# A change to a kernel

A Trainium2 kernel in raw Bass. Each change is traced through the code before it is run; then its result is given, and at the end why.

## The inputs

From the reference program:

~~~python
kernel_name = 'mk_pixart_seq_d2_seqx_r4_3214d6'
~~~

The reference program's inputs, by name, type and shape:

~~~text
x: float32 [32, 128, 256]
cond_1024: float32 [32, 256]
ctx_1024: float32 [32, 128, 256]
mask_BxS2_bf0: bool [32, 128]
L0_xcond_ada_w: float32 [256, 1536]
L0_xcond_ada_b: float32 [1536]
L0_xcond_qkv_w: float32 [256, 768]
L0_xcond_qkv_b: float32 [768]
L0_xcond_sa_proj_w: float32 [256, 256]
L0_xcond_sa_proj_b: float32 [256]
L0_xcond_q_w: float32 [256, 256]
L0_xcond_q_b: float32 [256]
L0_xcond_kv_w: float32 [256, 512]
L0_xcond_kv_b: float32 [512]
L0_xcond_ca_proj_w: float32 [256, 256]
L0_xcond_ca_proj_b: float32 [256]
L0_xcond_fc1_w: float32 [256, 1024]
L0_xcond_fc1_b: float32 [1024]
L0_xcond_fc2_w: float32 [1024, 256]
L0_xcond_fc2_b: float32 [256]
L1_xcond_ln1_w: float32 [512, 256]
L1_xcond_ln1_b: float32 [512]
L1_xcond_ln2_w: float32 [512, 256]
L1_xcond_ln2_b: float32 [512]
L1_xcond_ln3_w: float32 [512, 256]
L1_xcond_ln3_b: float32 [512]
L1_xcond_qkv_w: float32 [768, 256]
L1_xcond_sa_out_w: float32 [256, 256]
L1_xcond_q_w: float32 [256, 256]
L1_xcond_k_w: float32 [256, 256]
L1_xcond_v_w: float32 [256, 256]
L1_xcond_ca_out_w: float32 [256, 256]
L1_xcond_ffn_w1: float32 [1024, 256]
L1_xcond_ffn_b1: float32 [1024]
L1_xcond_ffn_w2: float32 [256, 1024]
L1_xcond_ffn_b2: float32 [256]
~~~

## The kernel

This version passes the check below. Parts that the changes do not touch are left out, as marked.

~~~python
from contextlib import ExitStack
import numpy as np
import concourse.bass as bass
from concourse import mybir
F32 = mybir.dt.float32
F32R = mybir.dt.float32r
BF16 = mybir.dt.bfloat16
U8 = mybir.dt.uint8
U32 = mybir.dt.uint32
ALU = mybir.AluOpType
ACT = mybir.ActivationFunctionType
AX = mybir.AxisListType
P = 128
B, N, D, H = 32, 128, 256, 16
HD = D // H
DF = 4 * D
CT = D // P
FT = DF // P
GB = 4
NG = B // GB
GN = GB * N
LAYERS = 2
EPS = (1e-6, 1e-5)
SCALE = HD ** -0.5
MASKED = -1e30
COPIES = 4
QUADS = 4
STEPS = GB * QUADS
SELF, CROSS = 0, 1
W_QKV = 0
W_SA = W_QKV + CT * 3 * D
W_Q = W_SA + CT * D
W_KV = W_Q + CT * D
W_CA = W_KV + CT * 2 * D
W_F1 = W_CA + CT * D
W_F2 = W_F1 + CT * DF
W_ALL = W_F2 + FT * D
CHUNK = W_ALL // 4
RING = 4
P_PROJ = RING
FIRST = {("k", 0, 0): 2, ("q", 0, 0): 3, ("v", 0, 0): 0, ("v", 0, 1): 1}
HALF = GN // 2
HIDDEN = 2 * FT
MLP_RING = 3
HID_SLOTS = 4
AT_TURN = 2
AT_RDEN, AT_MIX, AT_SCALE, AT_PROJ, AT_STATS, AT_Z, AT_LNT = 4, 6, 7, 9, 10, 11, 12
CROSS_FROM = 21
AT_MASK = 10
LAST_STEP = CROSS_FROM + QUADS * (GB - 1) + AT_LNT
SIDE = {1: (("k", 0, 1), P_PROJ), 3: (("q", 0, 1), P_PROJ), 15: (("k", 1, 0), P_PROJ),
        17: (("v", 1, 1), 1), 18: (("q", 1, 0), 0), 19: (("k", 1, 1), 2), 20: (("v", 1, 0), 3),
        26: (("q", 1, 1), P_PROJ)}
LOW, HIGH = range(0, 2), range(2, COPIES)
UNITS = list(FIRST) + [unit for unit, _ in SIDE.values()]
IN_BANK = [[u for u, r in list(FIRST.items()) + list(SIDE.values()) if r == bank] for bank in range(RING + 1)]
MOVED = [len(units) + len(range(r, HIDDEN, MLP_RING)) * (r < MLP_RING)
         for r, units in enumerate(IN_BANK)]
ROPED = [u for u in UNITS if u[0] != "v"]
SWAP_LAG = 1
SUM_AT = {7: ("q", 0, 1), 20: ("q", 1, 0), 28: ("q", 1, 1)}
MASK_AT = {6: ("k", 0, 1), 19: ("k", 1, 0), 24: ("k", 1, 1)}
AT_CTX = 6
SIDE_STEPS = sorted(SIDE)
def mlp_order(half):
    u = [("up", f) for f in range(HID_SLOTS)]
    for f in range(FT):
        u.append(("down", f))
        if f + HID_SLOTS < FT:
            u.append(("up", f + HID_SLOTS))
    return [(kind, FT * half + f) for kind, f in u]
FIRST_HALF, _rest = {}, mlp_order(0)
for _step, _n in zip(range(CROSS_FROM + 17, LAST_STEP + 1), (2, 2, 2, 1, 2, 2, 2, 3)):
    FIRST_HALF[_step], _rest = _rest[:_n], _rest[_n:]
assert not _rest
def batch_at(step, lag):
    for s, start in ((SELF, 0), (CROSS, CROSS_FROM)):
        b, r = divmod(step - start - lag, QUADS)
        if r == 0 and 0 <= b < GB:
            yield s, b
def roped_at(step, lag):
    return [SIDE[t][0] for t in (step - lag,) if t in SIDE and SIDE[t][0] in ROPED]
def quad_at(step, lag):
    for s, start in ((SELF, 0), (CROSS, CROSS_FROM)):
        if 0 <= step - start - lag < STEPS:
            yield s, step - start - lag
def build_blocks(nc, a, x_mid, gates_dram, out):
    ctx = ExitStack()
    with ctx:
        def sb(name, shape, dt=F32):
            return ctx.enter_context(nc.sbuf_tensor(name, shape, dt))
        def bank(name):
            return ctx.enter_context(nc.psum_tensor(name, [P, 512], F32))
        def sem(name):
            return ctx.enter_context(nc.semaphore(name))
# ... lines 96 to 140 left out
        probs_t = sb("probs_t", [P, 2, QUADS, 4, N])
        heads = sb("heads", [P, 2, CT, N])
        heads_hi = sb("heads_hi", [P, 2, CT, N], F32R)
        heads_lo = sb("heads_lo", [P, 2, CT, N], F32R)
        delta = sb("delta", [P, 2, D])
        gate_bias = raw[0:B, 0, :].rearrange("b (g c) -> b g c", g=2)
        gate_rows = raw[0:B, 1, :].rearrange("b (g c) -> b g c", g=2)
        hid = raw[:, :, 0:HALF]
        hid_hi = sb("hid_hi", [P, HID_SLOTS, HALF], F32R)
        hid_lo = sb("hid_lo", [P, HID_SLOTS, HALF], F32R)
        stage = probs_t[:, :, :, :, :].rearrange("p a q s n -> p (a q s n)")
        ring = [bank(f"ring{r}") for r in range(RING)]
# ... lines 153 to 166 left out
        w_lo_made = sem("w_lo_made")
        stored = sem("stored")
        x_loaded = sem("x_loaded")
        ctx_loaded = sem("ctx_loaded")
# ... lines 171 to 206 left out
        rden_moved = sem("rden_moved")
        heads_scaled = sem("heads_scaled")
        heads_hi_made = sem("heads_hi_made")
        heads_lo_made = sem("heads_lo_made")
        projected = sem("projected")
        hid_used = sem("hid_used")
        fc2_full = sem("fc2_full")
        y_moved = sem("y_moved")
        gated = sem("gated")
        x_updated = sem("x_updated")
        hid_hi_made = sem("hid_hi_made")
        hid_lo_made = sem("hid_lo_made")
        GATE_STORES = 1
        CONST_LOADS = 13
        def moved_by(eng, it, unit):
            bank, = (r for r, units in enumerate(IN_BANK) if unit in units)
            eng.wait_ge(moved[bank], it * MOVED[bank] + IN_BANK[bank].index(unit) + 1)
        def up_moved(eng, it, u):
            r = u % MLP_RING
            eng.wait_ge(moved[r], it * MOVED[r] + len(IN_BANK[r]) + u // MLP_RING + 1)
        def y_out(eng, it, j):
            eng.wait_ge(y_moved, it * 12 + 1 + j + 1)
        def x_ready(eng, layer, g, j):
            if layer == 0:
                eng.wait_ge(x_updated, g * 12 + j + 1)
            elif j < 8:
                y_out(eng, g + NG, j)
            else:
                eng.wait_ge(x_updated, g * 4 + 12 * NG + j - 8 + 1)
        block = ctx.enter_context(nc.Block())
        @block.sync
        def _(sp):
# ... lines 239 to 257 left out
            def load_weights(layer):
                for c, parts in enumerate(WEIGHTS[layer]):
                    n = 4 * layer + c
                    if n >= 2 and c >= 2:
                        sp.wait_ge(w_hi_made, n - 1)
                        sp.wait_ge(w_lo_made, n - 1)
                    for name, col, kt, width in parts:
                        at = col - c * CHUNK + (c % 2) * CHUNK
                        dst = stage[:, at:at + kt * width].rearrange("p (t n) -> p t n", t=kt)
                        sp.dma_start(dst, a[name].rearrange("(t p) n -> p t n", p=P)).then_inc(w_loaded[c % 2], 16)
            sp.wait_ge(mod_full, 2)
            load_weights(0)
            sp.wait_ge(y_moved, 1)
            sp.dma_start(gates_dram, gate_rows).then_inc(stored, 16)
            sp.wait_ge(stored, 16)
            def side(i):
                sp.dma_start(gate_now[:].rearrange("p b g c -> p (b g c)"),
                             gates_dram[bass.ds(i * GB, GB)].rearrange("b g c -> (b g c)")
                             .partition_broadcast(P)).then_inc(side_loaded, 16)
                sp.dma_start(mask_u8[:].bitcast(U32), a["mask"][bass.ds(i * (GN // 4), GN // 4)].partition_broadcast(P)).then_inc(side_loaded, 16)
            def load_ctx(i):
                sp.dma_start(ctxt[:], a["ctxT"][:, bass.ds(i * GN, GN)].rearrange("(t p) n -> p t n", p=P))\
                  .then_inc(ctx_loaded, 16)
            def load_x(src, i):
                sp.dma_start(x_new[:], src[bass.ds(i * GN, GN), :].rearrange("(b p) c -> p b c", p=P))\
                  .then_inc(x_loaded, 16)
            def store_x(dst, layer, i):
                x_ready(sp, layer, i, 11)
                sp.dma_start(dst[bass.ds(i * GN, GN), :].rearrange("(b p) c -> p b c", p=P), x[:]).then_inc(stored, 16)
            side(0)
            with sp.Fori(0, NG - 1) as i:
# ... lines 289 to 297 left out
            x_ready(sp, 0, NG - 1, 3)
            sp.wait_ge(stored, 16 * (GATE_STORES + NG - 1))
            load_x(x_mid, 0)
            sp.wait_ge(mixed, NG * 8)
            load_weights(1)
            x_ready(sp, 0, NG - 1, 11)
            store_x(x_mid, 0, NG - 1)
            sp.wait_ge(stored, 16 * (GATE_STORES + NG))
            with sp.Fori(0, NG - 1) as i:
                sp.wait_ge(ctx_lo_made, i + NG + 1)
# ... lines 308 to 313 left out
            store_x(out, 1, NG - 1)
            sp.wait_ge(stored, 16 * (GATE_STORES + LAYERS * NG))
            sp.wait_ge(x_loaded, 16 * (LAYERS * NG + 1))
        @block.tensor
        def _(pe):
            def product(dst, lhs, rhs, first, last):
                pe.matmul(dst, lhs[1], rhs[0], start=first, stop=False)
                pe.matmul(dst, lhs[0], rhs[1], start=False, stop=False)
                return pe.matmul(dst, lhs[0], rhs[0], start=False, stop=last)
            def w(col, kt, stride, lo, width):
                c = col + kt * stride + lo
                return w_hi[:, c:c + width], w_lo[:, c:c + width]
            def turn_z(it, k, b):
                pe.wait_ge(z_made, it * 12 + 4 * k + b + 1)
                if k > 0:
                    p_ln_free(it, z=True, n=4 * k + b)
                elif not (isinstance(it, int) and b == 0):
                    pe.wait_ge(ln_moved, it * 12 + b)
                for c in range(CT):
                    mm = pe.transpose(p_ln[:, c * P:(c + 1) * P], z[:, b, c * P:(c + 1) * P], ident[:])
                mm.then_inc(z_turned, 1)
# ... lines 335 to 357 left out
            def side_unit(it, step):
                unit, r = SIDE[step]
                if step == SIDE_STEPS[0]:
                    y_out(pe, it - 1, 11)
                elif r == P_PROJ:
                    p_proj_free(it, step)
                elif r < 2:
                    pe.wait_ge(exps_made, it * 32 + max(g for g in range(STEPS) if g % 3 == r) + 1)
                else:
                    pe.wait_ge(probs_moved, it * 32 + STEPS - 3 + r)
                make_unit(it, unit, p_proj if r == P_PROJ else ring[r]).then_inc(side_full, 1)
            def p_ln_free(it, z, n):
                uses = sorted([((CROSS_FROM if j >= 4 else 0) + QUADS * (j % 4) + AT_MIX, 0, j) for j in range(8)]
                              + [((CROSS_FROM if j >= 8 else 0) + QUADS * (j % 4) + AT_LNT, 1, j) for j in range(4, 12)])
                at = [u[1:] for u in uses].index((int(z), n))
                if at == 0:
                    pe.wait_ge(ln_moved, it * 12 + 4)
                elif uses[at - 1][1]:
                    pe.wait_ge(ln_moved, it * 12 + uses[at - 1][2] + 1)
                else:
                    pe.wait_ge(rden_moved, it * 8 + uses[at - 1][2] + 1)
            def p_proj_free(it, step, projection=False):
                sides = [t for t in SIDE_STEPS if SIDE[t][1] == P_PROJ]
                uses = sorted([(t, 1, n) for n, t in enumerate(sides)]
                              + [((CROSS_FROM if j >= 4 else 0) + QUADS * (j % 4) + AT_PROJ, 0, j) for j in range(8)])
                at = [n for n, (t, side, _) in enumerate(uses) if t == step and side == (not projection)][0]
                _, side, n = uses[at - 1]
                if side:
                    moved_by(pe, it, SIDE[sides[n]][0])
                else:
                    y_out(pe, it, n)
            def scores(it, layer, s, g):
# ... lines 390 to 399 left out
                G = s * STEPS + g
# ... lines 401 to 419 left out
            def turn_probs(it, s, g):
                pe.wait_ge(exps_made, it * 32 + s * STEPS + g + 1)
                if g < 2:
                    moved_by(pe, it, IN_BANK[2 + g][-s])
                if g >= 2 or s == CROSS:
                    pe.wait_ge(probs_moved, it * 32 + s * STEPS + g - 1)
                for h in range(4):
                    mm = pe.transpose(ring[2 + g % 2][:, h * N:(h + 1) * N], probs[:, (s * STEPS + g) % 3, h, :], ident[:])
                mm.then_inc(probs_turned, 1)
            def mix_values(it, s, b):
                pe.wait_ge(probs_moved, it * 32 + s * STEPS + QUADS * b + QUADS)
                moved_by(pe, it, ("v", s, b // 2))
                if 4 * s + b >= 1:
                    pe.wait_ge(heads_scaled, it * 8 + 4 * s + b)
                dst = mix
                for t in range(CT):
# ... lines 436 to 442 left out
            def turn_rden(it, s, b):
                pe.wait_ge(rden_spread, it * 8 + 4 * s + b + 1)
                p_ln_free(it, z=False, n=4 * s + b)
                for t in range(CT):
                    mm = pe.transpose(p_ln[:, t * P:(t + 1) * P], rden_wide[:, t * P:(t + 1) * P], ident[:])
                mm.then_inc(rden_turned, 1)
            def project(it, s, b):
                j = 4 * s + b
                pe.wait_ge(heads_hi_made, it * 8 + j + 1)
                pe.wait_ge(heads_lo_made, it * 8 + j + 1)
                p_proj_free(it, (CROSS_FROM if s else 0) + QUADS * b + AT_PROJ, projection=True)
                for t in range(CT):
                    mm = product(p_proj[:, 0:D], (heads_hi[:, b % 2, t, :], heads_lo[:, b % 2, t, :]),
                                 w(W_SA if s == SELF else W_CA, t, D, 0, D), t == 0, t == CT - 1)
                mm.then_inc(projected, 1)
            def up(it, u):
                if u == 2:
                    pe.wait_ge(probs_moved, it * 32 + 32)
# ... lines 461 to 471 left out
            def down(it, u):
                half, f = divmod(u, FT)
                pe.wait_ge(hid_hi_made, it * HIDDEN + u + 1)
                pe.wait_ge(hid_lo_made, it * HIDDEN + u + 1)
                if f == 0 and half == 0:
                    pe.wait_ge(probs_moved, it * 32 + 32)
                elif f == 0:
                    pe.wait_ge(heads_scaled, it * 8 + 8)
                    y_out(pe, it, 7)
                slot = u % HID_SLOTS
                for k in range(2):
                    mm = product(y_mlp[2 * half + k][:, 0:D],
                                 (hid_hi[:, slot, k * N:(k + 1) * N], hid_lo[:, slot, k * N:(k + 1) * N]),
                                 w(W_F2, f, D, 0, D), f == 0, f == FT - 1)
                    if f == FT - 1 and k == 0:
# ... lines 487 to 491 left out
            def mlp(it, kind, u):
                (up if kind == "up" else down)(it, u)
            def attention(it, layer):
                for step in range(LAST_STEP + 1):
                    for s, g in quad_at(step, 0):
                        scores(it, layer, s, g)
                    for s, g in quad_at(step, AT_TURN):
                        turn_probs(it, s, g)
                    for s, b in batch_at(step, AT_MIX):
                        turn_rden(it, s, b)
                        mix_values(it, s, b)
                    for s, b in batch_at(step, AT_PROJ):
                        project(it, s, b)
                    for s, b in batch_at(step, AT_LNT):
                        turn_z(it, s + 1, b)
                    if step in SIDE:
                        side_unit(it, step)
                    for unit in FIRST_HALF.get(step, ()):
                        mlp(it, *unit)
            pe.wait_ge(c_loaded, 16 * (CONST_LOADS - 1))
# ... lines 512 to 540 left out
            for layer in range(LAYERS):
                pe.wait_ge(w_hi_made, 4 * layer + 4)
                pe.wait_ge(w_lo_made, 4 * layer + 4)
                with pe.Fori(0, NG) as i:
# ... lines 545 to 548 left out
                    for kind, u in mlp_order(1):
                        mlp(it, kind, u)
                        for b in {("up", 11): (0,), ("down", 8): (1,), ("up", 15): (2,), ("down", 13): (3,)}.get((kind, u), ()):
                            turn_z(it + 1, 0, b)
        @block.scalar
        def _(act):
            def modulate(it, k, b):
                act.wait_ge(z_turned, it * 12 + 4 * k + b + 1)
                if not (isinstance(it, int) and b < 2):
                    act.wait_ge(xt_lo_made, it * 12 + 4 * k + b - 1)
                if k == 0 and b == 0:
                    act.wait_ge(first_copied, it + 1)
                if k == 1 and b == 0:
                    act.wait_ge(mod_copied, it + 1)
                for c in range(CT):
                    table, m = (mod_first, 0) if k == 0 else (mod_now, 4 * (k - 1))
                    op = act.activation(xt[:, b % 2, c, :], p_ln[:, c * P:(c + 1) * P], ACT.Identity,
                                        scale=table[:, m + c, b:b + 1], bias=table[:, m + 2 + c, b:b + 1])
                op.then_inc(ln_moved, 1)
                act.wait_ge(ln_moved, it * 12 + 4 * k + b + 1)
                act.copy(xt_hi[:, :, b * N:(b + 1) * N], xt[:, b % 2, :, :]).then_inc(xt_hi_made, 1)
            def move_unit(it, layer, unit, src, signal):
                kind, s, half = unit
                m = 2 * s + half
                if layer == 0 and kind == "q":
# ... lines 574 to 577 left out
                    op.then_inc(signal, 1)
                elif layer == 0:
                    if m:
                        act.wait_ge(keys_high, it * 4 + m)
# ... lines 582 to 584 left out
                    op.then_inc(signal, 1)
                elif kind == "v":
                    for k in range(2):
                        for e in range(2):
                            dst = v_pad[s][:, 2 * half + k].rearrange("p h w -> p (h w)")\
                                .rearrange("p (a e w) -> p a e w", a=H // 2, e=2)[:, :, e, e * HD:(e + 1) * HD]
                            op = act.copy(dst, src[:, k * D:(k + 1) * D].rearrange("p (a e d) -> p a e d", a=H // 2, e=2)
                                          [:, :, e, :])
                    op.then_inc(signal, 1)
# ... lines 594 to 598 left out
            def move_first(it, layer, n):
                unit, r = list(FIRST.items())[n]
                if unit[0] != "v" or layer == 1:
                    act.wait_ge(first_full, it * len(FIRST) + n + 1)
                    move_unit(it, layer, unit, ring[r], moved[r])
                if n == (0 if layer == 0 else 2):
                    low_keys(it, layer, list(FIRST)[0])
# ... lines 606 to 618 left out
            def move_side(it, layer, step):
                unit, r = SIDE[step]
                if unit[0] != "v":
                    act.wait_ge(side_full, it * len(SIDE) + SIDE_STEPS.index(step) + 1)
                    move_unit(it, layer, unit, (ring + [p_proj])[r], moved[r])
                    if layer == 0 and unit[0] == "k":
                        low_keys(it, layer, unit)
            def gelu(it, layer, u):
                act.wait_ge(up_full, it * HIDDEN + u + 1)
                if u >= 2:
                    act.wait_ge(hid_lo_made, it * HIDDEN + u - 1)
                m = 8 + FT * layer + u % FT
                act.activation(hid[:, u % 2, :], ring[u % MLP_RING][:, 0:HALF], ACT.Gelu, bias=bias_cols[:, m:m + 1])\
                   .then_inc(moved[u % MLP_RING], 1)
            def exps(it, s, g):
                b, q = divmod(g, QUADS)
                G = s * STEPS + g
                act.wait_ge(max_made, it * 32 + G + 1)
                if G >= 3:
                    act.wait_ge(probs_turned, it * 32 + G - 2)
                for h in range(4):
                    head = 8 * (h // 2) + 2 * q + h % 2
                    op = act.activation(probs[:, G % 3, h, :], score_banks[G % 3][:, h * N:(h + 1) * N], ACT.Exp,
                                        bias=neg_max[:, G % 3, h:h + 1], accum_out=row_sum[:, b % 2, head:head + 1])
                op.then_inc(exps_made, 1)
            def move_rden(it, s, b):
                act.wait_ge(rden_turned, it * 8 + 4 * s + b + 1)
                act.copy(rden_t[:], p_ln[:, 0:D]).then_inc(rden_moved, 1)
            def split_heads(it, s, b):
                act.wait_ge(heads_scaled, it * 8 + 4 * s + b + 1)
                act.copy(heads_hi[:, b % 2], heads[:, b % 2]).then_inc(heads_hi_made, 1)
            def attention(it, layer):
                for step in range(LAST_STEP + 1):
                    for s, g in quad_at(step, 0):
                        exps(it, s, g)
                    for s, b in batch_at(step, AT_MIX):
                        move_rden(it, s, b)
                    for s, b in batch_at(step, AT_SCALE):
                        split_heads(it, s, b)
                    for s, b in batch_at(step, AT_LNT):
                        modulate(it, s + 1, b)
                    if step in SIDE:
                        move_side(it, layer, step)
                    if layer == 1 and step in MASK_AT:
                        low_keys(it, layer, MASK_AT[step])
                    if step == AT_CTX:
                        act.wait_ge(ctx_loaded, (it + 1) * 16)
                        act.copy(ctx_hi[:], ctxt[:]).then_inc(ctx_hi_made, 1)
                    for kind, u in FIRST_HALF.get(step, ()):
                        if kind == "up":
                            gelu(it, layer, u)
            act.wait_ge(c_loaded, 16 * (CONST_LOADS - 1))
            act.activation(silu_tmp[:], cond[:], ACT.Exp, scale=-1.0).then_inc(silu_step, 1)
            def split_weights(layer):
                for c in range(4):
                    n = 4 * layer + c
                    act.wait_ge(w_loaded[c % 2], 16 * W_LOADS[n])
                    act.copy(w_hi[:, c * CHUNK:(c + 1) * CHUNK], stage[:, (c % 2) * CHUNK:(c % 2 + 1) * CHUNK])\
                       .then_inc(w_hi_made, 1)
            split_weights(0)
            for b in range(GB):
                modulate(0, 0, b)
            for layer in range(LAYERS):
                if layer:
                    split_weights(1)
                with act.Fori(0, NG) as i:
                    it = i + layer * NG
# ... lines 686 to 688 left out
                    for kind, u in mlp_order(1):
                        if kind == "up":
                            gelu(it, layer, u)
                            for b in {10: (0,), 11: (1,), 15: (2, 3)}.get(u, ()):
                                modulate(it + 1, 0, b)
        @block.vector
        def _(dve):
            def moments(it, layer, k, b):
                j = 4 * k + b
                if k == 0:
                    dve.wait_ge(x_loaded, (it + 1) * 16)
                else:
                    x_ready(dve, layer, it - layer * NG, j - 4)
                src = x_new if k == 0 else x
                dve.bn_stats(stats[:, b, :], src[:, b, :]).then_inc(stats_made, 1)
                dve.wait_ge(stats_made, it * 12 + j + 1)
                dve.sem_inc(dve_held, 1)
                dve.bn_aggr(mean_var[:, b, :], stats[:, b, :]).then_inc(moments_made, 1)
            def normalise(it, k, b):
                dve.wait_ge(rstd_made, it * 12 + 4 * k + b + 1)
                src = x_new if k == 0 else x
                dve.tensor_scalar(z[:, b, :], src[:, b, :], mean_var[:, b, 0:1], rstd[:, b:b + 1],
                                  ALU.subtract, ALU.mult).then_inc(z_made, 1)
            def put_values(layer, s, b, src):
                for e in range(2):
                    dst = v_pad[s][:, b].rearrange("p h w -> p (h w)").rearrange("p (a e w) -> p a e w", a=H // 2, e=2)\
                        [:, :, e, e * HD:(e + 1) * HD]
                    heads_of = src.rearrange("p (a e d) -> p a e d", a=H // 2, e=2)[:, :, e, :]
                    if layer == 0:
                        bias = bias_rows[:, s, :].rearrange("p (a e d) -> p a e d", a=H // 2, e=2)[:, :, e, :]
                        op = dve.tensor_tensor(dst, heads_of, bias, ALU.add)
                    else:
                        op = dve.tensor_copy(dst, heads_of)
                return op
            def swap(it, unit):
                kind, s, half = unit
                which = int(kind == "q")
                if kind == "k" and unit not in FIRST:
                    dve.wait_ge(keys_high, it * 4 + 2 * s + half)
                    dve.wait_ge(keys_low, it * 4 + 2 * s + half)
                moved_by(dve, it, unit)
                dve.sem_inc(dve_held, 1)
                dve.stream_shuffle(rot[:, which, :], raw[:, which, :], SWAP).then_inc(swapped, 1)
            def times_sin(it, unit):
                which = int(unit[0] == "q")
                dve.wait_ge(swapped, (it - NG) * len(ROPED) + ROPED.index(unit) + 1)
                table = sin_t[:].unsqueeze(1).broadcast_to([P, GB, N])
                rot3 = rot[:, which, :].rearrange("p (b n) -> p b n", b=GB)
                dve.tensor_tensor(rot3, rot3, table, ALU.mult).then_inc(sin_made, 1)
            def sum_rotated(it, unit):
                kind, s, half = unit
                g = it - NG
                dve.wait_ge(sin_made, g * 5 + (1 if kind == "k" else 2 + 2 * s + half))
                dve.wait_ge(cos_made, g * len(ROPED) + ROPED.index(unit) + 1)
                if kind == "k":
                    dve.tensor_tensor(rot[:, 0, :], raw[:, 0, :], rot[:, 0, :], ALU.add).then_inc(keys_summed, 1)
                else:
                    dve.tensor_tensor(q_t[:, :, half * HALF:(half + 1) * HALF],
                                      raw[:, 1, :].rearrange("p (t n) -> p t n", t=CT),
                                      rot[:, 1, :].rearrange("p (t n) -> p t n", t=CT), ALU.add).then_inc(queries_made, 1)
            def high_keys(it, layer, unit):
                _, s, half = unit
                if layer == 0:
                    moved_by(dve, it, unit)
                    src = raw
                else:
                    dve.wait_ge(keys_summed, (it - NG) * 4 + 2 * s + half + 1)
                    src = rot
                for e in HIGH:
                    op = dve.tensor_scalar(k_t[:, :, e, half * HALF:(half + 1) * HALF],
                                           src[:, 0, :].rearrange("p (t n) -> p t n", t=CT),
                                           head_mask[:, e:e + 1], None, ALU.mult)
                op.then_inc(keys_high, 1)
            def move_values(it, layer, unit, src, signal):
                _, s, half = unit
                for k in range(2):
                    op = put_values(layer, s, 2 * half + k, src[:, k * D:(k + 1) * D])
                op.then_inc(signal, 1)
            def move_first(it, n):
                unit, r = list(FIRST.items())[n]
                if unit[0] == "k":
                    high_keys(it, 0, unit)
                elif unit[0] == "v":
                    dve.wait_ge(first_full, it * len(FIRST) + n + 1)
                    move_values(it, 0, unit, ring[r], moved[r])
            def move_side(it, layer, step):
                unit, r = SIDE[step]
                if unit[0] == "v":
                    dve.wait_ge(side_full, it * len(SIDE) + SIDE_STEPS.index(step) + 1)
                    move_values(it, layer, unit, (ring + [p_proj])[r], moved[r])
                elif unit[0] == "k" and layer == 0:
                    high_keys(it, 0, unit)
            def row_max(it, s, g):
                dve.wait_ge(scored, it * 32 + s * STEPS + g + 1)
                G = s * STEPS + g
                dve.tensor_reduce(neg_max[:, G % 3, :], score_banks[G % 3][:].rearrange("p (h n) -> p h n", h=4),
                                  AX.X, ALU.max, negate=True).then_inc(max_made, 1)
            def move_probs(it, s, g):
                b, q = divmod(g, QUADS)
                dve.wait_ge(probs_turned, it * 32 + s * STEPS + g + 1)
                dve.tensor_copy(probs_t[:, b % 2, q].rearrange("p h n -> p (h n)"), ring[2 + g % 2][:])\
                   .then_inc(probs_moved, 1)
            def make_rden(it, s, b):
                j = 4 * s + b
                dve.wait_ge(exps_made, it * 32 + s * STEPS + QUADS * b + QUADS)
                dve.reciprocal(rden[:, b % 2, :], row_sum[:, b % 2, :]).then_inc(rden_made, 1)
                dve.wait_ge(rden_made, it * 8 + j + 1)
                dve.tensor_copy(rden_wide[:].rearrange("p (h d) -> p h d", h=H),
                                rden[:, b % 2, :].unsqueeze(2).broadcast_to([P, H, HD])).then_inc(rden_spread, 1)
            def scale_heads(it, s, b):
                j = 4 * s + b
                dve.wait_ge(mixed, it * 8 + j + 1)
                dve.wait_ge(rden_moved, it * 8 + j + 1)
                dve.tensor_tensor(heads[:, b % 2].rearrange("p t n -> p (t n)"), mix[:, 0:D], rden_t[:],
                                  ALU.mult).then_inc(heads_scaled, 1)
            def take_output(it, layer, j):
                b = j % 4
                if j < 8:
                    dve.wait_ge(projected, it * 8 + j + 1)
                    src = p_proj[:, 0:D]
                else:
                    dve.wait_ge(fc2_full, it * 4 + b + 1)
                    src = y_mlp[b][:, 0:D]
                if layer == 1 and j < 8:
                    if j == 0:
                        dve.wait_ge(stored, it * 16 + 16 * GATE_STORES)
                    dve.tensor_tensor(x[:, b, :], src, x_new[:, b, :] if j < 4 else x[:, b, :], ALU.add)\
                       .then_inc(y_moved, 1)
                else:
                    if j >= 2:
                        if layer == 0:
                            dve.wait_ge(x_updated, it * 12 + j - 1)
                        elif j >= 10:
                            dve.wait_ge(x_updated, (it - NG) * 4 + 12 * NG + j - 9)
                    row = 2 + j // 4 if layer == 0 else 5
                    dve.tensor_tensor(delta[:, j % 2, :], src, bias_rows[:, row, :], ALU.add).then_inc(y_moved, 1)
            def hi_hidden(it, u):
                up_moved(dve, it, u)
                if u >= HID_SLOTS:
                    dve.wait_ge(*slot_free(it, u - HID_SLOTS))
                dve.tensor_copy(hid_hi[:, u % HID_SLOTS, :], hid[:, u % 2, :]).then_inc(hid_hi_made, 1)
            def slot_free(it, u):
                half, f = divmod(u, FT)
                if f == FT - 1:
                    return fc2_full, it * 4 + 2 * half + 2
                return hid_used, it * (HIDDEN - 2) + u - half + 1
            def attention(it, layer):
                for step in range(LAST_STEP + 1):
                    if layer == 1 and step in SUM_AT:
                        sum_rotated(it, SUM_AT[step])
                    for s, g in quad_at(step, 0):
                        row_max(it, s, g)
                    for s, b in batch_at(step, AT_Z):
                        normalise(it, s + 1, b)
                    if layer == 0 and step == AT_MASK:
                        dve.wait_ge(side_loaded, (it + 1) * 32)
                        dve.tensor_scalar(mask_row[:], mask_u8[:], MASKED / P, None, ALU.mult).then_inc(mask_made, 1)
                    for s, g in quad_at(step, AT_TURN):
                        move_probs(it, s, g)
                    for s, b in batch_at(step, AT_RDEN):
                        make_rden(it, s, b)
                    for s, b in batch_at(step, AT_SCALE):
                        scale_heads(it, s, b)
                    for s, b in batch_at(step, AT_PROJ):
                        take_output(it, layer, 4 * s + b)
                    for s, b in batch_at(step, AT_STATS):
                        moments(it, layer, s + 1, b)
                    if step in SIDE:
                        move_side(it, layer, step)
                    if layer == 1:
                        for unit in roped_at(step, SWAP_LAG):
                            swap(it, unit)
                            if unit[0] == "q":
                                times_sin(it, unit)
                        if step in MASK_AT:
                            high_keys(it, layer, MASK_AT[step])
                    for kind, u in FIRST_HALF.get(step, ()):
                        if kind == "up":
                            hi_hidden(it, u)
            dve.memset(ones_row[:], 1.0).then_inc(ready, 1)
            for s in range(2):
                dve.memset(v_pad[s][:], 0.0).then_inc(ready, 1)
            dve.memset(mod[:, 5:7, 0:B], 1.0).then_inc(ready, 1)
            dve.memset(mod[:, 7:9, 0:B], 0.0).then_inc(ready, 1)
            dve.memset(mod[:, :, LAYERS * B:], 1.0).then_inc(ready, 1)
            for layer in range(LAYERS):
                dve.memset(eps_cols[:, layer:layer + 1], EPS[layer]).then_inc(ready, 1)
                dve.memset(mod[:, 4, layer * B:(layer + 1) * B], EPS[layer]).then_inc(ready, 1)
            dve.wait_ge(silu_step, 1)
            dve.tensor_scalar(silu_tmp[:], silu_tmp[:], 1.0, None, ALU.add).then_inc(silu_step, 1)
            dve.wait_ge(silu_step, 2)
            dve.reciprocal(silu_tmp[:], silu_tmp[:]).then_inc(silu_step, 1)
            dve.wait_ge(silu_step, 3)
            dve.tensor_tensor(silu[:], cond[:], silu_tmp[:], ALU.mult).then_inc(silu_step, 1)
            dve.tensor_scalar(bias_cols[:, 4:8], bias_cols[:, 4:8], SCALE, None, ALU.mult).then_inc(ready, 1)
            dve.wait_ge(mod_full, 1)
            def put_mod(layer, k, src, bias):
                row = 0 if k == 0 else 1 + 4 * k
                dve.tensor_tensor(mod[:, row:row + 4, layer * B:(layer + 1) * B],
                                  src.rearrange("p (m b) -> p m b", m=4),
                                  bias.unsqueeze(2).broadcast_to([P, 4, B]), ALU.add).then_inc(mod_step, 1)
            for m, k in enumerate((0, 2)):
                put_mod(0, k, mix[:, m * 4 * B:(m + 1) * 4 * B], bias_mod[:, 4 * m:4 * m + 4])
            dve.tensor_tensor(raw[0:B, 1, :], p_proj[0:B, :],
                              raw[0:B, 0, :], ALU.add).then_inc(y_moved, 1)
            dve.wait_ge(mod_full, 2)
            for k in range(3):
# ... lines 896 to 906 left out
            for b in range(GB):
                normalise(0, 0, b)
            tail = ("m0 m1 z0 z1 h8 o8 h9 o9 m2 h10 m3 h11 z2 z3 h12 h13 h14 h15 o10 o11").split()
            for layer in range(LAYERS):
                for c in range(4):
                    n = 4 * layer + c
                    dve.wait_ge(w_hi_made, n + 1)
                    dve.tensor_tensor(w_lo[:, c * CHUNK:(c + 1) * CHUNK], stage[:, (c % 2) * CHUNK:(c % 2 + 1) * CHUNK],
                                      w_hi[:, c * CHUNK:(c + 1) * CHUNK].bitcast(F32), ALU.subtract).then_inc(w_lo_made, 1)
                with dve.Fori(0, NG) as i:
                    it = i + layer * NG
                    dve.tensor_copy(mod_now[:], mod[:, 5:13, bass.ds(i * GB + layer * B, GB)]).then_inc(mod_copied, 1)
                    if layer == 0:
                        for n in range(len(FIRST)):
                            move_first(it, n)
                    else:
                        keys, queries = ROPED[0:2]
                        swap(it, keys)
                        times_sin(it, keys)
                        swap(it, queries)
                        sum_rotated(it, keys)
                        times_sin(it, queries)
                        sum_rotated(it, queries)
                        high_keys(it, layer, keys)
                    attention(it, layer)
                    dve.tensor_copy(mod_first[:], mod[:, 0:5, bass.ds(i * GB + (layer * B + GB), GB)])\
                       .then_inc(first_copied, 1)
                    for what in tail:
                        n = int(what[1:])
                        if what[0] == "h":
                            hi_hidden(it, n)
                        elif what[0] == "o":
                            take_output(it, layer, n)
                        elif what[0] == "m":
                            moments(it + 1, layer, 0, n)
                        else:
                            normalise(it + 1, 0, n)
        @block.gpsimd
        def _(pool):
            def make_rstd(it, layer, k, b):
                j = 4 * k + b
                pool.wait_ge(moments_made, it * 12 + j + 1)
                if k == 0 and b == 0:
                    pool.wait_ge(first_copied, it + 1)
                eps = mod_first[:, 4, 0:1] if k == 0 else eps_cols[:, layer:layer + 1]
                pool.tensor_tensor(var_eps[:, b:b + 1], mean_var[:, b, 1:2], eps, ALU.add).then_inc(eps_added, 1)
                pool.wait_ge(eps_added, it * 12 + j + 1)
                pool.tensor_tensor(rstd[:, b:b + 1], var_eps[:, b:b + 1], minus_half[:], ALU.pow).then_inc(rstd_made, 1)
            def split_xt(it, k, b):
                pool.wait_ge(xt_hi_made, it * 12 + 4 * k + b + 1)
                cols = slice(b * N, (b + 1) * N)
                pool.tensor_tensor(xt_lo[:, :, cols], xt[:, b % 2], xt_hi[:, :, cols].bitcast(F32), ALU.subtract)\
                    .then_inc(xt_lo_made, 1)
            def split_heads(it, s, b):
                pool.wait_ge(heads_hi_made, it * 8 + 4 * s + b + 1)
                pool.tensor_tensor(heads_lo[:, b % 2], heads[:, b % 2], heads_hi[:, b % 2].bitcast(F32), ALU.subtract)\
                    .then_inc(heads_lo_made, 1)
            def add_output(it, layer, j):
                b = j % 4
                if layer == 1 and j < 8:
                    return
                y_out(pool, it, j)
                if layer == 0 and not 4 <= j < 8:
                    g = j // 8
                    if j == 0:
                        pool.wait_ge(side_loaded, (it + 1) * 32)
                    pool.tensor_tensor(delta[:, j % 2, :], delta[:, j % 2, :], gate_now[:, b, g, :], ALU.mult)\
                        .then_inc(gated, 1)
                    pool.wait_ge(gated, it * 8 + (j if j < 4 else j - 4) + 1)
                if j == 0:
                    pool.wait_ge(stored, it * 16 + 16 * GATE_STORES)
                pool.tensor_tensor(x[:, b, :], x_new[:, b, :] if j < 4 else x[:, b, :], delta[:, j % 2, :], ALU.add)\
                    .then_inc(x_updated, 1)
            def times_cos(it, unit):
                n, which = ROPED.index(unit), int(unit[0] == "q")
                pool.wait_ge(swapped, (it - NG) * len(ROPED) + n + 1)
                blocks = lambda v: v[:, which, :].rearrange("p (b n) -> p b n", b=GB)
                pool.tensor_tensor(blocks(raw), blocks(raw), cos_t[:].unsqueeze(1).broadcast_to([P, GB, N]), ALU.mult)\
                    .then_inc(cos_made, 1)
            def finish_keys(it, unit):
                kind, s, half = unit
                g, n = it - NG, ROPED.index(unit)
                rot3 = rot[:, 0, :].rearrange("p (b n) -> p b n", b=GB)
                pool.tensor_tensor(rot3, rot3, sin_t[:].unsqueeze(1).broadcast_to([P, GB, N]), ALU.mult)\
                    .then_inc(sin_keys, 1)
                pool.wait_ge(cos_made, g * len(ROPED) + n + 1)
                pool.wait_ge(sin_keys, g * 3 + 2 * s + half)
                pool.tensor_tensor(rot[:, 0, :], raw[:, 0, :], rot[:, 0, :], ALU.add).then_inc(keys_summed, 1)
            def lo_hidden(it, u):
                pool.wait_ge(hid_hi_made, it * HIDDEN + u + 1)
                pool.tensor_tensor(hid_lo[:, u % HID_SLOTS, :], hid[:, u % 2, :],
                                   hid_hi[:, u % HID_SLOTS, :].bitcast(F32), ALU.subtract).then_inc(hid_lo_made, 1)
            def attention(it, layer):
                for step in range(LAST_STEP + 1):
                    for unit in roped_at(step, SWAP_LAG) if layer == 1 else ():
                        times_cos(it, unit)
                        if unit[0] == "k":
                            finish_keys(it, unit)
                    for s, b in batch_at(step, AT_SCALE):
                        split_heads(it, s, b)
                    for s, b in batch_at(step, AT_PROJ):
                        add_output(it, layer, 4 * s + b)
                    for s, b in batch_at(step, AT_STATS):
                        make_rstd(it, layer, s + 1, b)
                    for s, b in batch_at(step, AT_LNT):
                        split_xt(it, s + 1, b)
                    if step == AT_CTX:
                        pool.wait_ge(ctx_hi_made, it + 1)
                        pool.tensor_tensor(ctx_lo[:], ctxt[:], ctx_hi[:].bitcast(F32), ALU.subtract).then_inc(ctx_lo_made, 1)
                    for kind, u in FIRST_HALF.get(step, ()):
                        if kind == "up":
                            lo_hidden(it, u)
            pool.memset(minus_half[:], -0.5).then_inc(half_made, 1)
            pool.wait_ge(half_made, 1)
            for b in range(GB):
                make_rstd(0, 0, 0, b)
            for b in range(GB):
                split_xt(0, 0, b)
            tail = ("r0 r1 l8 l9 r2 l10 x0 r3 l11 x1 o8 l12 l13 o9 l14 l15 x2 x3 o10 o11").split()
            for layer in range(LAYERS):
                with pool.Fori(0, NG) as i:
                    it = i + layer * NG
                    if layer == 1:
                        times_cos(it, ROPED[0])
                        times_cos(it, ROPED[1])
                    attention(it, layer)
                    for what in tail:
                        n = int(what[1:])
                        if what[0] == "l":
                            lo_hidden(it, n)
                        elif what[0] == "o":
                            add_output(it, layer, n)
                        elif what[0] == "r":
                            make_rstd(it + 1, layer, 0, n)
                        else:
                            split_xt(it + 1, 0, n)
SWAP = [16 * (p // 16) + (p % 16 + HD // 2) % HD for p in range(32)]
WEIGHTS = [
    [[("L0_xcond_qkv_w", W_QKV, CT, 3 * D), ("L0_xcond_sa_proj_w", W_SA, CT, D)],
     [("L0_xcond_q_w", W_Q, CT, D), ("L0_xcond_kv_w", W_KV, CT, 2 * D), ("L0_xcond_ca_proj_w", W_CA, CT, D)],
     [("L0_xcond_fc1_w", W_F1, CT, DF)],
     [("L0_xcond_fc2_w", W_F2, FT, D)]],
    [[("L1_qkv_wT", W_QKV, CT, 3 * D), ("L1_sa_wT", W_SA, CT, D)],
     [("L1_q_wT", W_Q, CT, D), ("L1_kv_wT", W_KV, CT, 2 * D), ("L1_ca_wT", W_CA, CT, D)],
     [("L1_f1_wT", W_F1, CT, DF)],
     [("L1_f2_wT", W_F2, FT, D)]],
]
_PARTS = [len(c) for layer in WEIGHTS for c in layer]
W_LOADS = [sum(_PARTS[n % 2:n + 1:2]) for n in range(len(_PARTS))]
def rope_tables():
    half = HD // 2
    inv = (1.0 / np.float32(10000.0) ** (np.arange(half, dtype=np.float32) / np.float32(half))).astype(np.float32)
    ang = np.arange(N, dtype=np.float32)[None, :] * inv[:, None]
    cos, sin = np.cos(ang), np.sin(ang)
    return np.tile(cos, (P // half, 1)), np.tile(np.concatenate([-sin, sin]), (P // HD, 1))
def kernel(**inputs):
    import concourse.bacc as bacc
    from concourse.bass_utils import run_bass_kernel_spmd as run
    get = {k: np.asarray(v) for k, v in inputs.items()}
    cols = lambda v: v.reshape(-1, P).T
    zeros = np.zeros
    ada_b = get["L0_xcond_ada_b"].reshape(6, D)
    qkv_b = get["L0_xcond_qkv_b"].reshape(3, D)
    kv_b = get["L0_xcond_kv_b"].reshape(2, D)
    cos, sin = rope_tables()
    arrays = {
        "x": get["x"].reshape(B * N, D),
        "condT": get["cond_1024"].T,
        "ctxT": get["ctx_1024"].reshape(B * N, D).T,
        "mask": get["mask_BxS2_bf0"].reshape(B * N).view(np.uint32),
        "L0_xcond_ada_w": get["L0_xcond_ada_w"],
        "ln_wT": np.stack([get[f"L1_xcond_ln{k}_w"].T for k in (1, 2, 3)]),
        "bias_mod": np.concatenate([cols(ada_b[c]) for c in (1, 0, 4, 3)]
                                   + [cols(get[f"L1_xcond_ln{k}_b"]) for k in (1, 2, 3)], axis=1),
        "gate_bias": np.stack([ada_b[2], ada_b[5]]),
        "ident": np.eye(P, dtype=np.float32),
        "head_mask": (np.arange(P)[:, None] % (COPIES * HD) // HD == np.arange(COPIES)).astype(np.float32),
        "cos_t": cos,
        "sin_t": sin,
        "bias_rows": np.stack([qkv_b[2], kv_b[1], get["L0_xcond_sa_proj_b"], get["L0_xcond_ca_proj_b"],
                               get["L0_xcond_fc2_b"], get["L1_xcond_ffn_b2"]]),
        "bias_cols": np.concatenate([cols(qkv_b[1]), cols(kv_b[0]), cols(qkv_b[0]), cols(get["L0_xcond_q_b"]),
                                     cols(get["L0_xcond_fc1_b"]), cols(get["L1_xcond_ffn_b1"])], axis=1),
        "L1_qkv_wT": get["L1_xcond_qkv_w"].T,
        "L1_sa_wT": get["L1_xcond_sa_out_w"].T,
        "L1_q_wT": get["L1_xcond_q_w"].T,
        "L1_kv_wT": np.concatenate([get["L1_xcond_k_w"].T, get["L1_xcond_v_w"].T], axis=1),
        "L1_ca_wT": get["L1_xcond_ca_out_w"].T,
        "L1_f1_wT": get["L1_xcond_ffn_w1"].T,
        "L1_f2_wT": get["L1_xcond_ffn_w2"].T,
    }
    for name in ("qkv", "sa_proj", "q", "kv", "ca_proj", "fc1", "fc2"):
        arrays[f"L0_xcond_{name}_w"] = get[f"L0_xcond_{name}_w"]
    arrays = {k: np.ascontiguousarray(v) for k, v in arrays.items()}
    nc = bacc.Bacc("TRN2", target_bir_lowering=False, num_devices=1)
    a = {k: nc.dram_tensor(f"in_{k}", v.shape, mybir.dt.from_np(v.dtype), kind="ExternalInput").ap()
         for k, v in arrays.items()}
    x_mid = nc.dram_tensor("x_mid", (B * N, D), F32, kind="Internal").ap()
    gates = nc.dram_tensor("gates", (B, 2, D), F32, kind="Internal").ap()
    out = nc.dram_tensor("out", (B * N, D), F32, kind="ExternalOutput").ap()
# ... lines 1107 to 1110 left out
~~~

## The check

Each version is built for the chip and then run in the instruction-level simulator with its race detector on. The run must end, and the outputs must be finite and agree with the reference within bounds. A version can fail by a data race, a semaphore race, a deadlock, NaN or inf, wrong values, a read of memory that it has not written, or a refusal by the build. The simulator fills memory that was never written with NaN and refuses most reads of bytes that still belong to an earlier tile.

## Change 1, to the kernel above

~~~diff
--- before.py
+++ after.py
@@ -644,17 +644,12 @@
             def move_rden(it, s, b):
                 act.wait_ge(rden_turned, it * 8 + 4 * s + b + 1)
                 act.copy(rden_t[:], p_ln[:, 0:D]).then_inc(rden_moved, 1)
-            def split_heads(it, s, b):
-                act.wait_ge(heads_scaled, it * 8 + 4 * s + b + 1)
-                act.copy(heads_hi[:, b % 2], heads[:, b % 2]).then_inc(heads_hi_made, 1)
             def attention(it, layer):
                 for step in range(LAST_STEP + 1):
                     for s, g in quad_at(step, 0):
                         exps(it, s, g)
                     for s, b in batch_at(step, AT_MIX):
                         move_rden(it, s, b)
-                    for s, b in batch_at(step, AT_SCALE):
-                        split_heads(it, s, b)
                     for s, b in batch_at(step, AT_LNT):
                         modulate(it, s + 1, b)
                     if step in SIDE:
@@ -801,6 +796,11 @@
                 dve.wait_ge(rden_moved, it * 8 + j + 1)
                 dve.tensor_tensor(heads[:, b % 2].rearrange("p t n -> p (t n)"), mix[:, 0:D], rden_t[:],
                                   ALU.mult).then_inc(heads_scaled, 1)
+                dve.wait_ge(heads_scaled, it * 8 + j + 1)
+                dve.tensor_copy(heads_hi[:, b % 2], heads[:, b % 2]).then_inc(heads_hi_made, 1)
+                dve.wait_ge(heads_hi_made, it * 8 + j + 1)
+                dve.tensor_tensor(heads_lo[:, b % 2], heads[:, b % 2], heads_hi[:, b % 2].bitcast(F32), ALU.subtract)\
+                   .then_inc(heads_lo_made, 1)
             def take_output(it, layer, j):
                 b = j % 4
                 if j < 8:
@@ -809,9 +809,9 @@
                 else:
                     dve.wait_ge(fc2_full, it * 4 + b + 1)
                     src = y_mlp[b][:, 0:D]
+                if j == 0:
+                    dve.wait_ge(stored, it * 16 + 16 * GATE_STORES)
                 if layer == 1 and j < 8:
-                    if j == 0:
-                        dve.wait_ge(stored, it * 16 + 16 * GATE_STORES)
                     dve.tensor_tensor(x[:, b, :], src, x_new[:, b, :] if j < 4 else x[:, b, :], ALU.add)\
                        .then_inc(y_moved, 1)
                 else:
@@ -822,11 +822,14 @@
                             dve.wait_ge(x_updated, (it - NG) * 4 + 12 * NG + j - 9)
                     row = 2 + j // 4 if layer == 0 else 5
                     dve.tensor_tensor(delta[:, j % 2, :], src, bias_rows[:, row, :], ALU.add).then_inc(y_moved, 1)
-            def hi_hidden(it, u):
+            def split_hidden(it, u):
                 up_moved(dve, it, u)
                 if u >= HID_SLOTS:
                     dve.wait_ge(*slot_free(it, u - HID_SLOTS))
                 dve.tensor_copy(hid_hi[:, u % HID_SLOTS, :], hid[:, u % 2, :]).then_inc(hid_hi_made, 1)
+                dve.wait_ge(hid_hi_made, it * HIDDEN + u + 1)
+                dve.tensor_tensor(hid_lo[:, u % HID_SLOTS, :], hid[:, u % 2, :],
+                                  hid_hi[:, u % HID_SLOTS, :].bitcast(F32), ALU.subtract).then_inc(hid_lo_made, 1)
             def slot_free(it, u):
                 half, f = divmod(u, FT)
                 if f == FT - 1:
@@ -864,7 +867,7 @@
                             high_keys(it, layer, MASK_AT[step])
                     for kind, u in FIRST_HALF.get(step, ()):
                         if kind == "up":
-                            hi_hidden(it, u)
+                            split_hidden(it, u)
             dve.memset(ones_row[:], 1.0).then_inc(ready, 1)
             for s in range(2):
                 dve.memset(v_pad[s][:], 0.0).then_inc(ready, 1)
@@ -934,7 +937,7 @@
                     for what in tail:
                         n = int(what[1:])
                         if what[0] == "h":
-                            hi_hidden(it, n)
+                            split_hidden(it, n)
                         elif what[0] == "o":
                             take_output(it, layer, n)
                         elif what[0] == "m":
@@ -957,10 +960,6 @@
                 cols = slice(b * N, (b + 1) * N)
                 pool.tensor_tensor(xt_lo[:, :, cols], xt[:, b % 2], xt_hi[:, :, cols].bitcast(F32), ALU.subtract)\
                     .then_inc(xt_lo_made, 1)
-            def split_heads(it, s, b):
-                pool.wait_ge(heads_hi_made, it * 8 + 4 * s + b + 1)
-                pool.tensor_tensor(heads_lo[:, b % 2], heads[:, b % 2], heads_hi[:, b % 2].bitcast(F32), ALU.subtract)\
-                    .then_inc(heads_lo_made, 1)
             def add_output(it, layer, j):
                 b = j % 4
                 if layer == 1 and j < 8:
@@ -992,18 +991,12 @@
                 pool.wait_ge(cos_made, g * len(ROPED) + n + 1)
                 pool.wait_ge(sin_keys, g * 3 + 2 * s + half)
                 pool.tensor_tensor(rot[:, 0, :], raw[:, 0, :], rot[:, 0, :], ALU.add).then_inc(keys_summed, 1)
-            def lo_hidden(it, u):
-                pool.wait_ge(hid_hi_made, it * HIDDEN + u + 1)
-                pool.tensor_tensor(hid_lo[:, u % HID_SLOTS, :], hid[:, u % 2, :],
-                                   hid_hi[:, u % HID_SLOTS, :].bitcast(F32), ALU.subtract).then_inc(hid_lo_made, 1)
             def attention(it, layer):
                 for step in range(LAST_STEP + 1):
                     for unit in roped_at(step, SWAP_LAG) if layer == 1 else ():
                         times_cos(it, unit)
                         if unit[0] == "k":
                             finish_keys(it, unit)
-                    for s, b in batch_at(step, AT_SCALE):
-                        split_heads(it, s, b)
                     for s, b in batch_at(step, AT_PROJ):
                         add_output(it, layer, 4 * s + b)
                     for s, b in batch_at(step, AT_STATS):
@@ -1013,16 +1006,13 @@
                     if step == AT_CTX:
                         pool.wait_ge(ctx_hi_made, it + 1)
                         pool.tensor_tensor(ctx_lo[:], ctxt[:], ctx_hi[:].bitcast(F32), ALU.subtract).then_inc(ctx_lo_made, 1)
-                    for kind, u in FIRST_HALF.get(step, ()):
-                        if kind == "up":
-                            lo_hidden(it, u)
             pool.memset(minus_half[:], -0.5).then_inc(half_made, 1)
             pool.wait_ge(half_made, 1)
             for b in range(GB):
                 make_rstd(0, 0, 0, b)
             for b in range(GB):
                 split_xt(0, 0, b)
-            tail = ("r0 r1 l8 l9 r2 l10 x0 r3 l11 x1 o8 l12 l13 o9 l14 l15 x2 x3 o10 o11").split()
+            tail = ("r0 r1 r2 x0 r3 x1 o8 o9 x2 x3 o10 o11").split()
             for layer in range(LAYERS):
                 with pool.Fori(0, NG) as i:
                     it = i + layer * NG
@@ -1032,9 +1022,7 @@
                     attention(it, layer)
                     for what in tail:
                         n = int(what[1:])
-                        if what[0] == "l":
-                            lo_hidden(it, n)
-                        elif what[0] == "o":
+                        if what[0] == "o":
                             add_output(it, layer, n)
                         elif what[0] == "r":
                             make_rstd(it + 1, layer, 0, n)
~~~

### Trace

1. The diff, hunk by hunk:
   - scalar: `split_heads` goes (wait `heads_scaled`, write `heads_hi`, inc `heads_hi_made`), with its call at AT_SCALE.
   - vector `scale_heads`: gains the copy into `heads_hi` and the subtraction into `heads_lo`, each after a wait on its producer.
   - vector `take_output`: the `stored` wait at j == 0 now applies to both layers.
   - vector `split_hidden`: `hi_hidden` plus the `hid_lo` subtraction. Two call sites are renamed.
   - gpsimd: `split_heads` and `lo_hidden` go, with their calls. The tail becomes "r0 r1 r2 x0 r3 x1 o8 o9 x2 x3 o10 o11".

2. Operands. `dve.tensor_copy(heads_hi[:, b % 2], heads[:, b % 2])` is SBUF F32 to SBUF F32R, [128, 2, 128], the same kind of write as the existing one into `hid_hi`. Both subtractions have SBUF inputs starting at partition 0, so the different-quadrant hang in the Trainium skill's VectorE page does not arise. No buffer is added.

3. Same-engine reads. The Trainium skill's VectorE page warns that the DRAIN does not make a read-after-write safe. Here `heads` is read after `dve.wait_ge(heads_scaled, it * 8 + j + 1)`, `heads_hi` after `heads_hi_made` it*8+j+1, and `hid_hi` after `hid_hi_made` it*16+u+1. For it=0, j=0 the values are 1 and 1; for the last, it=15, j=7, they are 128 and 128; for u=15 at it=15, 256. Each semaphore gets one increment per item, all from VectorE, so counts match.

4. Is `heads_hi[b % 2]` rewritten while the projection of b-2 reads it? For b=2, `scale_heads` waits for `mixed` 3. TensorE issues project(0) at step 9 and mix_values(2) at step 14. The Trainium skill says matmuls complete in program order, so `mixed` 3 follows project(0). For j=4, project(2) is at step 17 and the mix at step 27. Across iterations, project(it, 7) precedes the next mix. This closes for `heads_lo` too.

5. The scalar queue lost its wait on `heads_scaled`. `move_rden` waits only on `rden_turned` and overwrites `rden_t`, which `scale_heads` of j-1 reads. What orders these now? `rden_turned` j+1 needs `rden_spread` j+1, from `make_rden` at step 4+4b. VectorE runs scale_heads(j-1) at step 3+4b and now stops there on `heads_scaled`. For j=1: scale at step 7, make_rden at step 8. For j=4: steps 19 and 25. So the read has finished before the transpose starts; closed by `turn_rden`'s wait on `rden_spread`.

6. Of the other scalar writes, `xt` waits for `xt_lo_made`, `probs` for `probs_turned`, and `row_sum` of b follows `max_made`, issued by VectorE after the reciprocal of b-2, which was waited on through `rden_made`. None of these leaned on the lost wait.

7. The gpsimd queue lost its place in the chain to TensorE. Formerly project(it, 0) needed `heads_lo_made` from gpsimd, behind that engine's o10 and o11 of it-1. That ordered `take_output(it, 0)`, which writes `delta[0]`, after gpsimd's reads in o10. In layer 0 the `x_updated` wait starts only at j >= 2. Is `delta` now overwritten early at j = 0 and 1? The moved line `dve.wait_ge(stored, it * 16 + 16 * GATE_STORES)` runs first. At it=1 it needs 32, the gate store plus store 0, and `store_x` begins with `x_ready(sp, layer, i, 11)`, i.e. `x_updated` 12. That is o11 of iteration 0. At it=7 it needs 128, store 6, hence `x_updated` 84. j=1 follows j=0 on the queue. Closed.

8. Layer 1: j=8 and 9 write `delta` without an `x_updated` wait, but the j=0 wait of the same iteration already covered store it-1. At it=8 it asks 144, the eight layer-0 stores plus the gates. VectorE's direct writes of `x` lie behind the same wait.

9. Can the wider `stored` wait deadlock? At it=0 the gate store gives 16, and it waits only for `y_moved` 1. For it=1 to 7, gpsimd's `add_output` j=0 waits for the same value already, and `moments(it, 1, 0)` needs its result. VectorE is held one step earlier, step 9 rather than 10; `mask_made` at step 10 now lies behind it. The body of the layer-0 sync loop is left out; the printed `store_x` itself waits only on a value of its own group. Later increments of `stored` need `x_updated` of the current group, so the wait has one meaning.

10. Hidden buffers. `gelu(u)` waits for `hid_lo_made` it*16+u-1, so hidden u-2 is split before `hid[u % 2]` is rewritten; both reads are now VectorE's and the lo increment comes last. u=2 needs 1, u=15 needs 14. Slots: at u=4, `slot_free` gives `hid_used` for u=0 before hi and lo are written. `down` waits for both semaphores. The next iteration's write of `raw` follows `first_full`, whose matmuls follow down(15) and so `hid_lo_made` 16.

11. Tail order. TensorE runs up 8 to 11, turn_z 0, down 8, turn_z 1, up 12. ScalarE runs gelu 8, 9, 10, modulate 0, gelu 11, modulate 1. VectorE: z0 and z1 need r0 and r1, first on gpsimd. h8, o8 (`fc2_full` from down 7), h9, o9 (`x_updated` it*12+8, from attention), m2, h10, m3, h11. gelu 11 needs `hid_lo` 9: done. gpsimd r2 follows m2; x0 needs modulate 0, which needs turn_z 0 and z0 only; r3 follows m3; then z2, z3 proceed. x1 needs modulate 1 and down 8, already fed by h8. o8 follows on gpsimd before VectorE's final o10 needs it. modulate 2 needs x0. No cycle.

12. The remaining gpsimd work: `split_xt` waits for `xt_hi_made`, whose chain through `z_turned` follows TensorE's earlier reads of those columns (turn_z 2 comes after up 15). `times_cos` waits for `swapped`, itself after `moved`. `add_output` waits for `y_out`. The waits inside the left-out parts of `up`, `make_unit` and `move_unit` cannot be checked.

13. Weighing. No fault follows from the printed lines. The riskiest new access is VectorE's write of `delta` at j=0 in layer 0, with the gpsimd chain gone; the `stored` wait before it closes it. Next is `rden_t`, closed by `turn_rden`'s wait on `rden_spread`. The residual risk is an unseen wait that relied on gpsimd's old position. The forecast is a pass.

Verdict before the run: it passes the check (chance of passing: 88 in 100).

### Result

The version passed the check.

## Why change 1 passed

A near version failed with a data race:

~~~text
RaceCondition: Single-core race (core 0)
WRITE(delta) without proper synchronization with prior op READ(delta) which is Pool instruction #73, but this WRITE is only synchronized with Pool instructions through #71.
Prior Instruction I-5603 :  PL TensorTensor wait:S[gated]>=R[Pool_tmp_5600] out=[dt.float32@x_set+512:[[1024, 128], [1, 256]]] in=[dt.float32@x_set+512:[[1024, 128], [1, 256]], dt.float32@delta_set:[[512, 128], [1, 256]]] op=AluOpType.add  update:S[x_updated]++1
[cut]
~~~

From that version to this one:

~~~diff
--- before.py
+++ after.py
@@ -810,7 +810,7 @@
                     dve.wait_ge(fc2_full, it * 4 + b + 1)
                     src = y_mlp[b][:, 0:D]
+                if j == 0:
+                    dve.wait_ge(stored, it * 16 + 16 * GATE_STORES)
                 if layer == 1 and j < 8:
-                    if j == 0:
-                        dve.wait_ge(stored, it * 16 + 16 * GATE_STORES)
                     dve.tensor_tensor(x[:, b, :], src, x_new[:, b, :] if j < 4 else x[:, b, :], ALU.add)\
                        .then_inc(y_moved, 1)
~~~

The riskiest place is `delta` in layer 0. The old kernel had no direct wait between Pool's last reads of `delta` in one iteration and VectorE's j == 0 write in the next. The order came from Pool's place in the chain: `project` waits for `heads_lo_made`, which Pool raised after `o10` and `o11`. The change moves that split to VectorE, and the `x_updated` wait covers only `j >= 2`. In its place, `dve.wait_ge(stored, it * 16 + 16 * GATE_STORES)` now runs for both layers. At it = 1 it asks for 32: gate store plus store 0, which follows `x_updated` 12, so `o10` and `o11` have finished.

The near version kept this wait under `if layer == 1 and j < 8:`. Its message names a Pool add waiting on `gated`, reading the first half of `delta` and updating `x_set+512` in place. By the code that is j = 10: `gated` excludes j = 6, and in-place `x` excludes j = 2. The overwriting instruction is not printed; it is likely the j == 0 write of the next iteration. The write was ordered only through Pool #71, and the read is #73.

The deciding rule comes from code and message: a write needs a wait chain reaching the other engine's last read.

The trace in hindsight. The forecast was right; step 7 decided it, and its values 32, 12, 128 and 84 recount correctly. The near run confirms its suspicion about `o10`.

Step 11 is false in "needs turn_z 0 and z0 only": `modulate` for k = 0, b = 0 also waits for `first_copied` and `xt_lo_made`, and stands behind gelu 10, which needs `hid_lo_made` at it*16+9, the split of h8. VectorE supplies `first_copied` and h8 without needing x0, so no cycle follows.

Step 9 is false where it says that the gate store "waits only for `y_moved` 1": on the sync queue it also stands behind `mod_full` 2 and `load_weights(0)`, which waits for `w_hi_made` and `w_lo_made` up to 2. ScalarE and VectorE raise these before their loops, so no deadlock follows.

Step 10's claim about `first_full` after down(15), and step 11's `fc2_full` after down 7, rest on left-out lines. The pass settles the doubts of steps 9 to 12 for the simulator only; no chip run is shown.

To carry over. When work moves off an engine whose semaphore also carried ordering for its earlier reads, list the buffers it read and check that each next writer, including the first writes of the next iteration, still waits past those reads.
